# Graph pipelining in a four-layer graph-attention stack: start schedule of the per-graph generators and the slot counts of the input and mask pools

A Trainium2 kernel in Tile, reviewed for correctness before it was run.

## The reference

~~~python
import numpy as np
import jax
import jax.numpy as jnp
def _softmax(x, axis=-1):
    return jax.nn.softmax(x, axis=axis)
def _gelu(x):
    return jax.nn.gelu(x, approximate=True)
def _silu(x):
    return jax.nn.silu(x)
def _sigmoid(x):
    return jax.nn.sigmoid(x)
def _layernorm(x, axis=-1, eps=1e-5):
    m = jnp.mean(x, axis=axis, keepdims=True)
    v = jnp.var(x, axis=axis, keepdims=True)
    return (x - m) / jnp.sqrt(v + eps)
def _scatter_add(tgt, idx, src, axis=0):
    return tgt.at[idx].add(src)
def _segment_sum(src, seg, n):
    return jax.ops.segment_sum(src, seg, n)
kernel_name = 'mk_adj_resnorm_d4_adj_512_cded54'
def setup_inputs(seed: int = 0):
    np.random.seed(seed)
    _w = jnp.asarray
    def _rec_inputs():
        import jax
        import jax.numpy as jnp
        _gk = jax.random.key(seed)
        x = -0.0002928 + 1 * jax.random.normal(jax.random.fold_in(_gk, 1), (128, 128, 512), jnp.float32)
        _w = (1.0 + jnp.arange(128, dtype=jnp.float32)) ** -0.5
        _w = _w / _w.mean()
        _pij = jnp.clip(0.03125 * _w[:, None] * _w[None, :], 0.0, 1.0)
        _a = jax.random.uniform(jax.random.fold_in(_gk, 2), (128, 128, 128)) < _pij
        adj = _a.astype(jnp.int32)
        return x, adj
    x, adj = _rec_inputs()
    def _L0_gnn_setup():
        import jax, jax.numpy as jnp
        import numpy as np
        NEG_SLOPE = 0.2
        key = jax.random.key(seed)
        k1, k2, k3, k4, k5 = jax.random.split(key, 5)
        B, N, H = (8, 1024, 512)
        node_features = jax.random.normal(k1, (B, N, H), dtype=jnp.float32)
        adjacency_matrix = jax.random.randint(k2, (B, N, N), 0, 2, dtype=jnp.int32)
        scale = 1.0 / np.sqrt(2 * H)
        attn_w_src = jax.random.uniform(k3, (H,), jnp.float32, -scale, scale)
        attn_w_dst = jax.random.uniform(k4, (H,), jnp.float32, -scale, scale)
        attn_b = jax.random.uniform(k5, (1,), jnp.float32, -scale, scale)
        return {'node_features': node_features, 'adjacency_matrix': adjacency_matrix, 'attn_w_src': attn_w_src, 'attn_w_dst': attn_w_dst, 'attn_b': attn_b}
    _L0_gnn_all = _L0_gnn_setup()
    _L0_gnn_in = {k: v for k, v in _L0_gnn_all.items() if k in ('attn_w_src', 'attn_w_dst', 'attn_b', )}
    del _L0_gnn_all
    def _L1_gnn_setup():
        import jax, jax.numpy as jnp
        import numpy as np
        NEG_INF = -1000000000.0
        NEG_SLOPE = 0.2
        def gat_layer(x, mask, W, a_src, a_dst, bias, concat):
            B, N, _ = x.shape
            H, F = a_src.shape
            xl = (x @ W).reshape(B, N, H, F)
            asrc = jnp.einsum('bnhf,hf->bnh', xl, a_src)
            adst = jnp.einsum('bnhf,hf->bnh', xl, a_dst)
            e = jax.nn.leaky_relu(asrc[:, :, None, :] + adst[:, None, :, :], NEG_SLOPE)
            e = jnp.where(mask[..., None], e, NEG_INF)
            attn = jax.nn.softmax(e, axis=1)
            out = jnp.einsum('bsdh,bshf->bdhf', attn, xl)
            if concat:
                out = out.reshape(B, N, H * F)
            else:
                out = out.mean(axis=2)
            return out + bias
        key = jax.random.key(seed)
        ks = jax.random.split(key, 10)
        B, N, Din, Fh, H, Dout = (8, 1024, 512, 256, 4, 512)
        s = 0.05
        return {'adj': jax.random.randint(ks[0], (B, N, N), 0, 2, dtype=jnp.int32), 'x': jax.random.normal(ks[1], (B, N, Din), dtype=jnp.float32), 'W1': jax.random.normal(ks[2], (Din, H * Fh), dtype=jnp.float32) * s, 'att_src1': jax.random.normal(ks[3], (H, Fh), dtype=jnp.float32) * s, 'att_dst1': jax.random.normal(ks[4], (H, Fh), dtype=jnp.float32) * s, 'b1': jax.random.normal(ks[5], (H * Fh,), dtype=jnp.float32) * s, 'W2': jax.random.normal(ks[6], (H * Fh, Dout), dtype=jnp.float32) * s, 'att_src2': jax.random.normal(ks[7], (1, Dout), dtype=jnp.float32) * s, 'att_dst2': jax.random.normal(ks[8], (1, Dout), dtype=jnp.float32) * s, 'b2': jax.random.normal(ks[9], (Dout,), dtype=jnp.float32) * s}
    _L1_gnn_all = _L1_gnn_setup()
    _L1_gnn_in = {k: v for k, v in _L1_gnn_all.items() if k in ('W1', 'att_src1', 'att_dst1', 'b1', 'W2', 'att_src2', 'att_dst2', 'b2', )}
    del _L1_gnn_all
    def _L2_gnn_setup():
        import jax, jax.numpy as jnp
        import numpy as np
        NEG_INF = -9000000000000000.0
        ALPHA = 0.2
        key = jax.random.key(seed)
        k1, k2, k3, k4, k5 = jax.random.split(key, 5)
        B, N, F_in, F_out, H = (4, 2048, 512, 64, 8)
        x = jax.random.normal(k1, (B, N, F_in), dtype=jnp.float32)
        adj = jax.random.randint(k2, (B, N, N), 0, 2, dtype=jnp.int32)
        W = jax.random.normal(k3, (H, F_in, F_out), dtype=jnp.float32) * (1.0 / np.sqrt(F_in))
        a1 = jax.random.normal(k4, (H, F_out), dtype=jnp.float32) * (1.0 / np.sqrt(2 * F_out))
        a2 = jax.random.normal(k5, (H, F_out), dtype=jnp.float32) * (1.0 / np.sqrt(2 * F_out))
        return {'x': x, 'adj': adj, 'W': W, 'a1': a1, 'a2': a2}
    _L2_gnn_all = _L2_gnn_setup()
    _L2_gnn_in = {k: v for k, v in _L2_gnn_all.items() if k in ('W', 'a1', 'a2', )}
    del _L2_gnn_all
    def _L3_gnn_setup():
        import jax, jax.numpy as jnp
        import numpy as np
        ALPHA = 0.2
        NEG_INF = -1000000000.0
        key = jax.random.key(seed)
        k1, k2, k3, k4 = jax.random.split(key, 4)
        B, N, IN, OUT = (8, 2048, 512, 32)
        graph_input = jax.random.normal(k1, (B, N, IN), dtype=jnp.float32)
        adj = jax.random.randint(k2, (B, N, N), 0, 2, dtype=jnp.int32)
        W_fc = jax.random.normal(k3, (OUT, IN), dtype=jnp.float32) * (1.0 / np.sqrt(IN))
        W_attn = jax.random.normal(k4, (1, 2 * OUT), dtype=jnp.float32) * (1.0 / np.sqrt(2 * OUT))
        return {'graph_input': graph_input, 'adj': adj, 'W_fc': W_fc, 'W_attn': W_attn}
    _L3_gnn_all = _L3_gnn_setup()
    _L3_gnn_in = {k: v for k, v in _L3_gnn_all.items() if k in ('W_fc', 'W_attn', )}
    del _L3_gnn_all
    return {
        "x": x,
        "adj": adj,
        "L0_gnn_attn_w_src": _L0_gnn_in["attn_w_src"],
        "L0_gnn_attn_w_dst": _L0_gnn_in["attn_w_dst"],
        "L0_gnn_attn_b": _L0_gnn_in["attn_b"],
        "L1_gnn_W1": _L1_gnn_in["W1"],
        "L1_gnn_att_src1": _L1_gnn_in["att_src1"],
        "L1_gnn_att_dst1": _L1_gnn_in["att_dst1"],
        "L1_gnn_b1": _L1_gnn_in["b1"],
        "L1_gnn_W2": _L1_gnn_in["W2"],
        "L1_gnn_att_src2": _L1_gnn_in["att_src2"],
        "L1_gnn_att_dst2": _L1_gnn_in["att_dst2"],
        "L1_gnn_b2": _L1_gnn_in["b2"],
        "L2_gnn_W": _L2_gnn_in["W"],
        "L2_gnn_a1": _L2_gnn_in["a1"],
        "L2_gnn_a2": _L2_gnn_in["a2"],
        "L3_gnn_W_fc": _L3_gnn_in["W_fc"],
        "L3_gnn_W_attn": _L3_gnn_in["W_attn"],
    }
def reference(x, adj, L0_gnn_attn_w_src, L0_gnn_attn_w_dst, L0_gnn_attn_b, L1_gnn_W1, L1_gnn_att_src1, L1_gnn_att_dst1, L1_gnn_b1, L1_gnn_W2, L1_gnn_att_src2, L1_gnn_att_dst2, L1_gnn_b2, L2_gnn_W, L2_gnn_a1, L2_gnn_a2, L3_gnn_W_fc, L3_gnn_W_attn):
    import jax
    import jax.numpy as jnp
    def _L0_gnn_ref(node_features, adjacency_matrix, attn_w_src, attn_w_dst, attn_b):
        import jax, jax.numpy as jnp
        import numpy as np
        NEG_SLOPE = 0.2
        B, N, H = node_features.shape
        s_src = jnp.einsum('bnh,h->bn', node_features, attn_w_src)
        s_dst = jnp.einsum('bnh,h->bn', node_features, attn_w_dst)
        scores = s_src[:, :, None] + s_dst[:, None, :] + attn_b[0]
        scores = jax.nn.leaky_relu(scores, negative_slope=NEG_SLOPE)
        adj = adjacency_matrix.astype(jnp.float32) + jnp.eye(N, dtype=jnp.float32)[None]
        scores = jnp.where(adj == 0, -jnp.inf, scores)
        attn = jax.nn.softmax(scores, axis=-1)
        return jnp.einsum('bij,bjh->bih', attn, node_features)
    def _L1_gnn_ref(adj, x, W1, att_src1, att_dst1, b1, W2, att_src2, att_dst2, b2):
        import jax, jax.numpy as jnp
        import numpy as np
        NEG_INF = -1000000000.0
        NEG_SLOPE = 0.2
        def gat_layer(x, mask, W, a_src, a_dst, bias, concat):
            B, N, _ = x.shape
            H, F = a_src.shape
            xl = (x @ W).reshape(B, N, H, F)
            asrc = jnp.einsum('bnhf,hf->bnh', xl, a_src)
            adst = jnp.einsum('bnhf,hf->bnh', xl, a_dst)
            e = jax.nn.leaky_relu(asrc[:, :, None, :] + adst[:, None, :, :], NEG_SLOPE)
            e = jnp.where(mask[..., None], e, NEG_INF)
            attn = jax.nn.softmax(e, axis=1)
            out = jnp.einsum('bsdh,bshf->bdhf', attn, xl)
            if concat:
                out = out.reshape(B, N, H * F)
            else:
                out = out.mean(axis=2)
            return out + bias
        B, N, _ = adj.shape
        mask = (adj > 0) | jnp.eye(N, dtype=bool)[None]
        h = jax.nn.elu(gat_layer(x, mask, W1, att_src1, att_dst1, b1, concat=True))
        h = gat_layer(h, mask, W2, att_src2, att_dst2, b2, concat=False)
        return h
    def _L2_gnn_ref(x, adj, W, a1, a2):
        import jax, jax.numpy as jnp
        import numpy as np
        NEG_INF = -9000000000000000.0
        ALPHA = 0.2
        h = jnp.einsum('bnf,hfo->bhno', x, W)
        s1 = jnp.einsum('bhno,ho->bhn', h, a1)
        s2 = jnp.einsum('bhno,ho->bhn', h, a2)
        e = jax.nn.leaky_relu(s1[..., :, None] + s2[..., None, :], negative_slope=ALPHA)
        mask = (adj > 0)[:, None, :, :]
        attn = jax.nn.softmax(jnp.where(mask, e, NEG_INF), axis=-1)
        h_prime = jnp.einsum('bhnm,bhmo->bhno', attn, h)
        B, H, N, Fo = h_prime.shape
        return jnp.transpose(h_prime, (0, 2, 1, 3)).reshape(B, N, H * Fo)
    def _L3_gnn_ref(graph_input, adj, W_fc, W_attn):
        import jax, jax.numpy as jnp
        import numpy as np
        ALPHA = 0.2
        NEG_INF = -1000000000.0
        h = jnp.einsum('bni,oi->bno', graph_input, W_fc)
        out_dim = W_fc.shape[0]
        a1 = W_attn[0, :out_dim]
        a2 = W_attn[0, out_dim:]
        f1 = jnp.einsum('bno,o->bn', h, a1)
        f2 = jnp.einsum('bno,o->bn', h, a2)
        scores = jax.nn.leaky_relu(f1[:, :, None] + f2[:, None, :], negative_slope=ALPHA)
        scores = jnp.where(adj == 0, NEG_INF, scores)
        attn = jax.nn.softmax(scores, axis=2)
        h_prime = jnp.einsum('bnm,bmi->bni', attn, graph_input)
        return jax.nn.elu(h_prime)
    x = _layernorm(x + _L0_gnn_ref(x, adj, L0_gnn_attn_w_src, L0_gnn_attn_w_dst, L0_gnn_attn_b), axis=-1)
    x = _layernorm(x + _L1_gnn_ref(adj, x, L1_gnn_W1, L1_gnn_att_src1, L1_gnn_att_dst1, L1_gnn_b1, L1_gnn_W2, L1_gnn_att_src2, L1_gnn_att_dst2, L1_gnn_b2), axis=-1)
    x = _layernorm(x + _L2_gnn_ref(x, adj, L2_gnn_W, L2_gnn_a1, L2_gnn_a2), axis=-1)
    x = _layernorm(x + _L3_gnn_ref(x, adj, L3_gnn_W_fc, L3_gnn_W_attn), axis=-1)
    return x
~~~

## The kernel before

This version deadlocked:

~~~text
DeadlockException: Deadlock detected!
Tile m3_8_2817 (needed by I-2825, InstTensorScalarPtr from kernel.py::219) is waiting for a slot of tag 'm3' of pool 'sm' (bufs=8); all of that tag's slots are held by m3_0_245, m3_1_272, m3_2_311, m3_3_367, m3_4_1505, m3_5_1561, m3_6_1618, m3_7_1679.
Tile adj_13_4117 (needed by I-4118, InstDMACopy from kernel.py::132) is waiting for a slot of tag 'adj' of pool 'io' (bufs=5); all of that tag's slots are held by adj_10_2860, adj_11_2915, adj_12_2976, adj_8_1664, adj_9_2805.
Tile m0_12_4132 (needed by I-4135, InstTensorScalarPtr from kernel.py::219) is waiting for a slot of tag 'm0' of pool 'sm' (bufs=8); all of that tag's slots are held by m0_10_2933, m0_11_2994, m0_4_1508, m0_5_1564, m0_6_1621, m0_7_1682, m0_8_2820, m0_9_2876.
Tile x0_9_2803 (needed by I-2804, InstDMACopy from kernel.py::130) is waiting for a slot of tag 'x0' of pool 'io' (bufs=5); all of that tag's slots are held by x0_4_350, x0_5_1491, x0_6_1546, x0_7_1601, x0_8_1662.
Tile x2_3_1068 (needed by I-1069, InstTensorScalarPtr from kernel.py::329) is waiting for a slot of tag 'x2' of pool 'wk' (bufs=3); all of that tag's slots are held by x2_0_866, x2_1_937, x2_2_997.
Tile m2_9_2874 (needed by I-2880, InstTensorScalarPtr from kernel.py::219) is waiting for a slot of tag 'm2' of pool 'sm' (bufs=8); all of that tag's slots are held by m2_1_273, m2_2_312, m2_3_368, m2_4_1506, m2_5_1562, m2_6_1619, m2_7_1680, m2_8_2818.
[cut]
~~~

~~~python
from contextlib import ExitStack
import concourse.bass as bass
import concourse.tile as tile
from concourse import mybir
from concourse.masks import make_identity
from concourse._compat import with_exitstack
F32 = mybir.dt.float32
I32 = mybir.dt.int32
AF = mybir.ActivationFunctionType
ALU = mybir.AluOpType
AX = mybir.AxisListType
P = 128
SLOPE = 0.2
EPS = 1e-5
BIG = float(2.0**100)
FMAX = 3.0e38
IN_FLIGHT = 4
PHASES = 4
@with_exitstack
def tile_gat_stack(
    ctx: ExitStack,
    tc: tile.TileContext,
    x: bass.AP,
    adj: bass.AP,
    w0_src: bass.AP,
    w0_dst: bass.AP,
    b0: bass.AP,
    w1: bass.AP,
    a1_src: bass.AP,
    a1_dst: bass.AP,
    b1: bass.AP,
    w2: bass.AP,
    a2_src: bass.AP,
    a2_dst: bass.AP,
    b2: bass.AP,
    wh: bass.AP,
    ah1: bass.AP,
    ah2: bass.AP,
    w_fc: bass.AP,
    w_attn: bass.AP,
    out: bass.AP,
):
    nc = tc.nc
    B, N, F = x.shape
    H1, FH = a1_src.shape
    HF = H1 * FH
    H2, FO = ah1.shape
    KF = F // P
    KH = HF // P
    OUT = w_fc.shape[0]
    assert N == P and F == 512 and HF == 1024 and H2 * FO == F
    const = ctx.enter_context(tc.tile_pool(name="const", bufs=1))
    psum = ctx.enter_context(tc.tile_pool(name="psum", bufs=8, space=bass.MemoryType.PSUM))
    def bank(name):
        return psum.tile([P, 512], F32, tag="ps", name=name)
    ident = const.tile([P, P], F32, name="ident")
    make_identity(nc, ident)
    ones = const.tile([P, P], F32, name="ones")
    nc.vector.memset(ones, 1.0)
    noneye = const.tile([P, P], F32, name="noneye")
    nc.vector.tensor_sub(noneye, ones, ident)
    eye_i = const.tile([P, P], I32, name="eye_i")
    nc.vector.tensor_copy(eye_i, ident)
    neghalf = const.tile([P, 1], F32, name="neghalf")
    nc.vector.memset(neghalf, -0.5)
    def rows(ap, n, name, pool=const):
        t = pool.tile([P, n], F32, name=name)
        nc.scalar.dma_start(out=t, in_=ap.partition_broadcast(P))
        return t
    w0s = rows(w0_src, F, "w0s")
    w0d = rows(w0_dst, F, "w0d")
    b0t = rows(b0, 1, "b0t")
    b1t = rows(b1, HF, "b1t")
    b2t = rows(b2, F, "b2t")
    w1t = const.tile([P, KF, HF], F32, name="w1t")
    nc.scalar.dma_start(out=w1t, in_=w1.rearrange("(k p) c -> p k c", p=P))
    w2t = const.tile([P, KH, F], F32, name="w2t")
    nc.scalar.dma_start(out=w2t, in_=w2.rearrange("(k p) c -> p k c", p=P))
    wht = const.tile([P, KF, H2, FO], F32, name="wht")
    for h in range(H2):
        nc.scalar.dma_start(out=wht[:, :, h, :], in_=wh[h].rearrange("(k p) o -> p k o", p=P))
    wc1 = const.tile([P, KF, 2 * H1], F32, name="wc1")
    wc2 = const.tile([P, KH, 2], F32, name="wc2")
    wc3 = const.tile([P, KF, 2 * H2], F32, name="wc3")
    wf = const.tile([P, 2, F], F32, name="wf")
    with tc.tile_pool(name="setup", bufs=1) as setup:
        for s, a in enumerate((a1_src, a1_dst)):
            at = rows(a.rearrange("h f -> (h f)"), HF, f"a1_{s}", setup)
            for k in range(KF):
                pr = setup.tile([P, H1, FH], F32, tag="pr1", name=f"pr1_{s}_{k}", bufs=2)
                nc.vector.tensor_mul(pr.rearrange("p h f -> p (h f)"), w1t[:, k, :], at)
                nc.vector.tensor_reduce(
                    out=wc1[:, k, s * H1 : (s + 1) * H1], in_=pr, op=ALU.add, axis=AX.X
                )
        for s, a in enumerate((a2_src, a2_dst)):
            at = rows(a.rearrange("h f -> (h f)"), F, f"a2_{s}", setup)
            for k in range(KH):
                pr = setup.tile([P, F], F32, tag="pr2", name=f"pr2_{s}_{k}", bufs=2)
                nc.vector.tensor_mul(pr, w2t[:, k, :], at)
                nc.vector.tensor_reduce(out=wc2[:, k, s : s + 1], in_=pr, op=ALU.add, axis=AX.X)
        for s, a in enumerate((ah1, ah2)):
            at = rows(a.rearrange("h f -> (h f)"), F, f"ah_{s}", setup)
            for k in range(KF):
                pr = setup.tile([P, H2, FO], F32, tag="pr3", name=f"pr3_{s}_{k}", bufs=2)
                nc.vector.tensor_mul(
                    pr.rearrange("p h f -> p (h f)"), wht[:, k].rearrange("p h f -> p (h f)"), at
                )
                nc.vector.tensor_reduce(
                    out=wc3[:, k, s * H2 : (s + 1) * H2], in_=pr, op=ALU.add, axis=AX.X
                )
        fc = setup.tile([OUT, F], F32, name="fc")
        nc.scalar.dma_start(out=fc, in_=w_fc)
        ac = setup.tile([OUT, 2], F32, name="ac")
        for s in range(2):
            nc.scalar.dma_start(
                out=ac[:, s : s + 1],
                in_=w_attn[0:1, s * OUT : (s + 1) * OUT].rearrange("u o -> o u"),
            )
        for s in range(2):
            acb = setup.tile([OUT, P], F32, name=f"acb_{s}")
            nc.vector.tensor_copy(acb, ac[:, s : s + 1].to_broadcast([OUT, P]))
            pf = bank(f"pf_{s}")
            nc.tensor.matmul(pf, lhsT=acb, rhs=fc, start=True, stop=True)
            nc.vector.tensor_copy(wf[:, s, :], pf)
    io = ctx.enter_context(tc.tile_pool(name="io", bufs=IN_FLIGHT + 1))
    wk = ctx.enter_context(tc.tile_pool(name="wk", bufs=3))
    sm = ctx.enter_context(tc.tile_pool(name="sm", bufs=2 * IN_FLIGHT))
    def load(g):
        xt = io.tile([P, F], F32, tag="x0", name=f"x0_{g}")
        nc.sync.dma_start(out=xt, in_=x[g])
        at = io.tile([P, P], I32, tag="adj", name=f"adj_{g}")
        nc.sync.dma_start(out=at, in_=adj[g])
        return xt, at
    def attend(g, lay, src, dst, mask, nh, res):
        n = f"{lay}_{g}"
        dg = wk.tile([P, 4, P], F32, tag="diag", name=f"dg_{n}")
        nc.gpsimd.tensor_mul(
            dg[:, :nh, :],
            ident.unsqueeze(1).to_broadcast([P, nh, P]),
            dst.unsqueeze(2).to_broadcast([P, nh, P]),
        )
        yield
        pd = bank(f"pd_{n}")
        nc.tensor.matmul(
            pd[:, : nh * P],
            lhsT=ones,
            rhs=dg[:, :nh, :].rearrange("p h j -> p (h j)"),
            start=True,
            stop=True,
        )
        yield
        z = wk.tile([P, 4, P], F32, tag="z", name=f"z_{n}", bufs=4)
        for h in range(nh):
            nc.scalar.activation(
                z[:, h, :], pd[:, h * P : (h + 1) * P], AF.Identity, bias=src[:, h : h + 1]
            )
        yield
        nc.vector.scalar_tensor_tensor(
            out=z[:, :nh, :], in0=z[:, :nh, :], scalar=SLOPE, in1=z[:, :nh, :],
            op0=ALU.mult, op1=ALU.max,
        )
        nm = sm.tile([P, 4], F32, tag="nm", name=f"nm_{n}")
        for h in range(nh):
            nc.vector.tensor_tensor_reduce(
                out=z[:, h, :], in0=z[:, h, :], in1=mask, scale=-1.0, scalar=FMAX,
                op0=ALU.add, op1=ALU.min, accum_out=nm[:, h : h + 1],
            )
        yield
        rs = sm.tile([P, 4], F32, tag="rs", name=f"rs_{n}")
        for h in range(nh):
            nc.scalar.activation(
                z[:, h, :], z[:, h, :], AF.Exp, bias=nm[:, h : h + 1], scale=-1.0,
                accum_out=rs[:, h : h + 1],
            )
        yield
        ri = sm.tile([P, 4], F32, tag="ri", name=f"ri_{n}")
        nc.vector.reciprocal(ri[:, :nh], rs[:, :nh])
        pp = bank(f"pp_{n}")
        for h in range(nh):
            nc.tensor.transpose(pp[:, h * P : (h + 1) * P], z[:, h, :], ident)
        yield
        pt = wk.tile([P, 4, P], F32, tag="pt", name=f"pt_{n}", bufs=4)
        nc.vector.tensor_copy(
            pt[:, :nh, :].rearrange("p h i -> p (h i)"), pp[:, : nh * P]
        )
        yield
        res.append((pt, ri))
    def norm(y, n):
        st = sm.tile([P, 6], F32, tag="st", name=f"st_{n}")
        nc.vector.bn_stats(st, y)
        mv = sm.tile([P, 2], F32, tag="mv", name=f"mv_{n}")
        nc.vector.bn_aggr(mv, st)
        yield
        rd = sm.tile([P, 1], F32, tag="rd", name=f"rd_{n}")
        nc.gpsimd.tensor_scalar_add(rd, mv[:, 1:2], EPS)
        nc.gpsimd.tensor_tensor(out=rd, in0=rd, in1=neghalf, op=ALU.pow)
        yield
        nc.vector.tensor_scalar(
            out=y, in0=y, scalar1=mv[:, 0:1], scalar2=rd, op0=ALU.subtract, op1=ALU.mult
        )
        yield
    def transposed(src, nk, name, tag):
        t = wk.tile([P, nk, P], F32, tag=tag, name=name)
        for c in range(nk // 4):
            pb = bank(f"{name}_p{c}")
            for k in range(4):
                kk = 4 * c + k
                nc.tensor.transpose(pb[:, k * P : (k + 1) * P], src[:, kk * P : (kk + 1) * P], ident)
            yield t, pb, c
    def graph(g, loaded):
        x0, adj_t = loaded
        m3 = sm.tile([P, P], F32, tag="m3", name=f"m3_{g}")
        m2 = sm.tile([P, P], F32, tag="m2", name=f"m2_{g}")
        m1 = sm.tile([P, P], F32, tag="m1", name=f"m1_{g}")
        m0 = sm.tile([P, P], F32, tag="m0", name=f"m0_{g}")
        ae = sm.tile([P, P], I32, tag="ae", name=f"ae_{g}", bufs=2)
        nc.gpsimd.tensor_tensor(out=ae, in0=adj_t, in1=eye_i, op=ALU.add)
        for m, a, op in ((m0, ae, ALU.is_equal), (m2, adj_t, ALU.is_le), (m3, adj_t, ALU.is_equal)):
            nc.gpsimd.tensor_scalar(
                out=m, in0=a, scalar1=0.0, scalar2=-BIG, op0=op, op1=ALU.mult
            )
        sc0 = sm.tile([P, 2], F32, tag="sc0", name=f"sc0_{g}")
        for s, (wv, init) in enumerate(((w0s, b0t), (w0d, 0.0))):
            jk = wk.tile([P, F], F32, tag="junk", name=f"jk0_{g}_{s}", bufs=2)
            nc.vector.tensor_tensor_reduce(
                out=jk, in0=x0, in1=wv, scale=1.0, scalar=init, op0=ALU.mult, op1=ALU.add,
                accum_out=sc0[:, s : s + 1],
            )
        yield
        res = []
        yield from attend(g, "l0", sc0[:, 0:1], sc0[:, 1:2], m0, 1, res)
        pt, ri = res.pop()
        pm = bank(f"pm_{g}")
        nc.tensor.transpose(pm[:, :P], m2, ident)
        pa = bank(f"pa0_{g}")
        nc.tensor.matmul(pa, lhsT=pt[:, 0, :], rhs=x0, start=True, stop=True)
        yield
        nc.vector.tensor_mul(m1, pm[:, :P], noneye)
        x1 = wk.tile([P, F], F32, tag="x1", name=f"x1_{g}")
        nc.vector.scalar_tensor_tensor(
            out=x1, in0=pa, scalar=ri[:, 0:1], in1=x0, op0=ALU.mult, op1=ALU.add
        )
        yield from norm(x1, f"n0_{g}")
        for xT, pb, _ in transposed(x1, KF, f"x1T_{g}", "xT"):
            yield
            nc.scalar.copy(xT.rearrange("p k i -> p (k i)"), pb)
        xb = wk.tile([P, F], F32, tag="xb", name=f"xb_{g}")
        nc.gpsimd.tensor_add(xb, x1, b2t)
        yield
        pc = bank(f"pc1_{g}")
        for k in range(KF):
            nc.tensor.matmul(
                pc[:, : 2 * H1], lhsT=xT[:, k, :], rhs=wc1[:, k, :],
                start=(k == 0), stop=(k == KF - 1),
            )
        sc1 = sm.tile([P, 2 * H1], F32, tag="sc1", name=f"sc1_{g}")
        nc.vector.tensor_copy(sc1, pc[:, : 2 * H1])
        xl = wk.tile([P, HF], F32, tag="xl", name=f"xl_{g}")
        for c in range(2):
            px = bank(f"px1_{g}_{c}")
            for k in range(KF):
                nc.tensor.matmul(
                    px, lhsT=xT[:, k, :], rhs=w1t[:, k, c * 512 : (c + 1) * 512],
                    start=(k == 0), stop=(k == KF - 1),
                )
            if c == 0:
                nc.scalar.copy(xl[:, :512], px)
            else:
                nc.vector.tensor_copy(xl[:, 512:], px)
        yield
        yield from attend(g, "l1", sc1[:, H1:], sc1[:, :H1], m1, H1, res)
        pt, ri = res.pop()
        z1 = wk.tile([P, HF], F32, tag="z1", name=f"z1_{g}", bufs=2)
        t1 = wk.tile([P, HF], F32, tag="t1", name=f"t1_{g}", bufs=2)
        for c in range(2):
            pa = bank(f"pa1_{g}_{c}")
            for u in range(2):
                h = 2 * c + u
                nc.tensor.matmul(
                    pa[:, u * FH : (u + 1) * FH], lhsT=pt[:, h, :],
                    rhs=xl[:, h * FH : (h + 1) * FH], start=True, stop=True,
                )
            yield
            for u in range(2):
                h = 2 * c + u
                cols = slice(h * FH, (h + 1) * FH)
                nc.vector.scalar_tensor_tensor(
                    out=z1[:, cols], in0=pa[:, u * FH : (u + 1) * FH], scalar=ri[:, h : h + 1],
                    in1=b1t[:, cols], op0=ALU.mult, op1=ALU.add,
                )
        nc.vector.tensor_scalar_min(t1, z1, 0.0)
        yield
        nc.scalar.activation(t1, t1, AF.Exp)
        yield
        nc.vector.scalar_tensor_tensor(
            out=z1, in0=z1, scalar=0.0, in1=t1, op0=ALU.max, op1=ALU.add
        )
        yield
        for hT, pb, c in transposed(z1, KH, f"h1T_{g}", "hT"):
            yield
            dst = hT[:, 4 * c : 4 * c + 4, :].rearrange("p k i -> p (k i)")
            if c == 0:
                nc.scalar.activation(dst, pb, AF.Copy, bias=-1.0)
            else:
                nc.vector.tensor_scalar_add(dst, pb, -1.0)
        yield
        pc = bank(f"pc2_{g}")
        for k in range(KH):
            nc.tensor.matmul(
                pc[:, :2], lhsT=hT[:, k, :], rhs=wc2[:, k, :],
                start=(k == 0), stop=(k == KH - 1),
            )
        sc2 = sm.tile([P, 2], F32, tag="sc2", name=f"sc2_{g}")
        nc.vector.tensor_copy(sc2, pc[:, :2])
        px = bank(f"px2_{g}")
        for k in range(KH):
            nc.tensor.matmul(
                px, lhsT=hT[:, k, :], rhs=w2t[:, k, :], start=(k == 0), stop=(k == KH - 1)
            )
        xl2 = wk.tile([P, F], F32, tag="xl2", name=f"xl2_{g}")
        nc.scalar.copy(xl2, px)
        yield
        yield from attend(g, "l2", sc2[:, 1:2], sc2[:, 0:1], m1, 1, res)
        pt, ri = res.pop()
        pa = bank(f"pa2_{g}")
        nc.tensor.matmul(pa, lhsT=pt[:, 0, :], rhs=xl2, start=True, stop=True)
        yield
        x2 = wk.tile([P, F], F32, tag="x2", name=f"x2_{g}")
        nc.vector.scalar_tensor_tensor(
            out=x2, in0=pa, scalar=ri[:, 0:1], in1=xb, op0=ALU.mult, op1=ALU.add
        )
        yield from norm(x2, f"n1_{g}")
        for xT, pb, _ in transposed(x2, KF, f"x2T_{g}", "xT"):
            yield
            nc.scalar.copy(xT.rearrange("p k i -> p (k i)"), pb)
        yield
        pc = bank(f"pc3_{g}")
        for k in range(KF):
            nc.tensor.matmul(
                pc[:, : 2 * H2], lhsT=xT[:, k, :], rhs=wc3[:, k, :],
                start=(k == 0), stop=(k == KF - 1),
            )
        sc3 = sm.tile([P, 2 * H2], F32, tag="sc3", name=f"sc3_{g}")
        nc.vector.tensor_copy(sc3, pc[:, : 2 * H2])
        px = bank(f"px3_{g}")
        for k in range(KF):
            nc.tensor.matmul(
                px, lhsT=xT[:, k, :], rhs=wht[:, k].rearrange("p h o -> p (h o)"),
                start=(k == 0), stop=(k == KF - 1),
            )
        xl3 = wk.tile([P, F], F32, tag="xl2", name=f"xl3_{g}")
        nc.scalar.copy(xl3, px)
        yield
        x3 = wk.tile([P, F], F32, tag="x3", name=f"x3_{g}")
        for q in range(H2 // 4):
            src = sc3[:, 4 * q : 4 * q + 4]
            dst = sc3[:, H2 + 4 * q : H2 + 4 * q + 4]
            yield from attend(g, f"l3{q}", src, dst, m2, 4, res)
            pt, ri = res.pop()
            pa = bank(f"pa3_{g}_{q}")
            for u in range(4):
                h = 4 * q + u
                nc.tensor.matmul(
                    pa[:, u * FO : (u + 1) * FO], lhsT=pt[:, u, :],
                    rhs=xl3[:, h * FO : (h + 1) * FO], start=True, stop=True,
                )
            yield
            cols = slice(q * 4 * FO, (q + 1) * 4 * FO)
            nc.vector.tensor_mul(
                x3[:, cols].rearrange("p (h o) -> p h o", h=4),
                pa[:, : 4 * FO].rearrange("p (h o) -> p h o", h=4),
                ri.unsqueeze(2).to_broadcast([P, 4, FO]),
            )
        nc.vector.tensor_add(x3, x3, x2)
        yield from norm(x3, f"n2_{g}")
        sc4 = sm.tile([P, 2], F32, tag="sc4", name=f"sc4_{g}")
        for s in range(2):
            jk = wk.tile([P, F], F32, tag="junk", name=f"jk3_{g}_{s}", bufs=2)
            nc.vector.tensor_tensor_reduce(
                out=jk, in0=x3, in1=wf[:, s, :], scale=1.0, scalar=0.0, op0=ALU.mult, op1=ALU.add,
                accum_out=sc4[:, s : s + 1],
            )
        yield
        yield from attend(g, "l4", sc4[:, 0:1], sc4[:, 1:2], m3, 1, res)
        pt, ri = res.pop()
        pa = bank(f"pa4_{g}")
        nc.tensor.matmul(pa, lhsT=pt[:, 0, :], rhs=x3, start=True, stop=True)
        yield
        y = wk.tile([P, F], F32, tag="y", name=f"y_{g}")
        t3 = wk.tile([P, F], F32, tag="t3", name=f"t3_{g}", bufs=2)
        nc.vector.tensor_scalar_mul(y, pa, ri[:, 0:1])
        nc.vector.tensor_scalar_min(t3, y, 0.0)
        yield
        nc.scalar.activation(t3, t3, AF.Exp)
        yield
        nc.vector.scalar_tensor_tensor(
            out=t3, in0=t3, scalar=-1.0, in1=x3, op0=ALU.add, op1=ALU.add
        )
        nc.vector.scalar_tensor_tensor(
            out=y, in0=y, scalar=0.0, in1=t3, op0=ALU.max, op1=ALU.add
        )
        yield from norm(y, f"n3_{g}")
        nc.sync.dma_start(out=out[g], in_=y)
    loads = {g: load(g) for g in range(min(1, B))}
    active, nxt, tick = [], 0, 0
    while active or nxt < B:
        if nxt < B and len(active) < IN_FLIGHT and tick >= PHASES * nxt:
            if nxt + 1 < B:
                loads[nxt + 1] = load(nxt + 1)
            active.append(graph(nxt, loads.pop(nxt)))
            nxt += 1
        active = [a for a in active if next(a, a) is not a]
        tick += 1
_INS = [
    "x", "adj",
    "L0_gnn_attn_w_src", "L0_gnn_attn_w_dst", "L0_gnn_attn_b",
    "L1_gnn_W1", "L1_gnn_att_src1", "L1_gnn_att_dst1", "L1_gnn_b1",
    "L1_gnn_W2", "L1_gnn_att_src2", "L1_gnn_att_dst2", "L1_gnn_b2",
    "L2_gnn_W", "L2_gnn_a1", "L2_gnn_a2",
    "L3_gnn_W_fc", "L3_gnn_W_attn",
]
_OUTS = [((128, 128, 512), "float32")]
def kernel(**inputs):
    import numpy as _np
    import concourse.bacc as _bacc
    import concourse.tile as _tile
    from concourse import mybir as _mybir
    from concourse.bass_utils import run_bass_kernel_spmd as _run
    nc = _bacc.Bacc("TRN2", target_bir_lowering=False, num_devices=1)
    arrays, args = {}, []
    for name in _INS:
        a = _np.ascontiguousarray(inputs[name])
        arrays[f"in_{name}_dram"] = a
        args.append(nc.dram_tensor(f"in_{name}_dram", a.shape, _mybir.dt.from_np(a.dtype), kind="ExternalInput").ap())
    for i, (shape, dtype) in enumerate(_OUTS):
        dt = _mybir.dt.from_np(_np.dtype(dtype))
        args.append(nc.dram_tensor(f"out_{i}_dram", shape, dt, kind="ExternalOutput").ap())
    with _tile.TileContext(nc) as tc:
        tile_gat_stack(tc, *args)
    r = _run(nc, [arrays], core_ids=[0])
    got = tuple(r.results[0][f"out_{i}_dram"] for i in range(len(_OUTS)))
    return got[0]
~~~

## The change

The kernel runs 128 independent graphs through four attention layers with residual layer norms. Each graph is a generator that yields between short phases, so instructions of several graphs are interleaved for the engines. This version starts one graph every `STAGGER = 20` ticks instead of every 4 with a cap of four. Graphs in flight then sit in different layers and need few slots of the same tag. The `io` pool falls to three slots, and the masks get slot counts sized to their lifetimes.

~~~diff
--- before.py
+++ after.py
@@ -13,10 +13,9 @@
 SLOPE = 0.2
 EPS = 1e-5
 BIG = float(2.0**100)
 FMAX = 3.0e38
-IN_FLIGHT = 4
-PHASES = 4
+STAGGER = 20
 @with_exitstack
 def tile_gat_stack(
     ctx: ExitStack,
     tc: tile.TileContext,
@@ -121,11 +120,11 @@
             nc.vector.tensor_copy(acb, ac[:, s : s + 1].to_broadcast([OUT, P]))
             pf = bank(f"pf_{s}")
             nc.tensor.matmul(pf, lhsT=acb, rhs=fc, start=True, stop=True)
             nc.vector.tensor_copy(wf[:, s, :], pf)
-    io = ctx.enter_context(tc.tile_pool(name="io", bufs=IN_FLIGHT + 1))
+    io = ctx.enter_context(tc.tile_pool(name="io", bufs=3))
     wk = ctx.enter_context(tc.tile_pool(name="wk", bufs=3))
-    sm = ctx.enter_context(tc.tile_pool(name="sm", bufs=2 * IN_FLIGHT))
+    sm = ctx.enter_context(tc.tile_pool(name="sm", bufs=8))
     def load(g):
         xt = io.tile([P, F], F32, tag="x0", name=f"x0_{g}")
         nc.sync.dma_start(out=xt, in_=x[g])
         at = io.tile([P, P], I32, tag="adj", name=f"adj_{g}")
@@ -208,12 +207,12 @@
                 nc.tensor.transpose(pb[:, k * P : (k + 1) * P], src[:, kk * P : (kk + 1) * P], ident)
             yield t, pb, c
     def graph(g, loaded):
         x0, adj_t = loaded
-        m3 = sm.tile([P, P], F32, tag="m3", name=f"m3_{g}")
-        m2 = sm.tile([P, P], F32, tag="m2", name=f"m2_{g}")
-        m1 = sm.tile([P, P], F32, tag="m1", name=f"m1_{g}")
-        m0 = sm.tile([P, P], F32, tag="m0", name=f"m0_{g}")
+        m3 = sm.tile([P, P], F32, tag="m3", name=f"m3_{g}", bufs=6)
+        m2 = sm.tile([P, P], F32, tag="m2", name=f"m2_{g}", bufs=6)
+        m1 = sm.tile([P, P], F32, tag="m1", name=f"m1_{g}", bufs=6)
+        m0 = sm.tile([P, P], F32, tag="m0", name=f"m0_{g}", bufs=3)
         ae = sm.tile([P, P], I32, tag="ae", name=f"ae_{g}", bufs=2)
         nc.gpsimd.tensor_tensor(out=ae, in0=adj_t, in1=eye_i, op=ALU.add)
         for m, a, op in ((m0, ae, ALU.is_equal), (m2, adj_t, ALU.is_le), (m3, adj_t, ALU.is_equal)):
             nc.gpsimd.tensor_scalar(
@@ -400,12 +399,12 @@
             out=y, in0=y, scalar=0.0, in1=t3, op0=ALU.max, op1=ALU.add
         )
         yield from norm(y, f"n3_{g}")
         nc.sync.dma_start(out=out[g], in_=y)
-    loads = {g: load(g) for g in range(min(1, B))}
+    loads = {0: load(0)}
     active, nxt, tick = [], 0, 0
     while active or nxt < B:
-        if nxt < B and len(active) < IN_FLIGHT and tick >= PHASES * nxt:
+        if nxt < B and tick == STAGGER * nxt:
             if nxt + 1 < B:
                 loads[nxt + 1] = load(nxt + 1)
             active.append(graph(nxt, loads.pop(nxt)))
             nxt += 1
~~~

## The check

The check is the build for the chip, then a run in the instruction-level simulator with its race detector on. The run must end, and the outputs must be finite and agree with the reference within bounds. The ways it can end:

A. it passes
B. a data race: two accesses to the same memory (SBUF, PSUM or DRAM) that nothing orders, a PSUM bank conflict among them
C. a semaphore race: a wait that different increments can meet, or an increment or clear that is not ordered with a wait and can change what the wait sees
D. deadlock or hang: instructions wait on each other for ever, whether the build finds the cycle, the simulator stops, or the run times out
E. NaN or inf turns up in an output or on the way
F. wrong values: finite, but they differ from the reference by more than the check allows
G. a read of memory that was never written or still holds another tile's data, or an access out of bounds
H. the build refuses the kernel: no space, an operand or instruction that the hardware rules do not allow, or a check of the builder such as low-precision accumulation
I. the chip stops the program with an error

## The review, before the run

**Slots (the changed area).** A slot is taken at a tile's first write, and one tag's tiles are first written in code order. If every first write in code order finds a free slot, the earliest unfinished instruction can always run, so no slot cycle exists. The test is therefore to count live tiles in code order.

Counting yields, a graph has segments 0 to 78:
- `attend` starts at 1 (l0), 15 (l1), 31 (l2), 45 and 53 (l30, l31) and 65 (l4), and takes seven yields each time.
- `norm` starts at 9, 39, 61 and 75.
- The output DMA is in segment 78.

With `tick == STAGGER * nxt`, graph g runs segment k at tick 20g+k, older graphs first. At most four graphs are active, at k, k+20, k+40 and k+60. The equality test cannot be missed, because `nxt` rises exactly once per 20 ticks.

Lifetimes as [first write, last access], against slots:
- `x0`: loaded 20 ticks ahead, [-20, 9]; 2 live of 3. `adj`: [-20, 0]; 2 of 3.
- `m3`: [0, 68]; 4 of 6. `m2`: [0, 56]; 3 of 6. `m1`: [9, 34]; 2 of 6. `m0`: [0, 4]; 1 of 3. `ae` dies in segment 0.
- `xb`: [13, 39]; 2 of 3.
- `x2`: [39, 61]; the older graph is at 59 when the next `x2` is written, so 2 of 3. The earlier version needed 4 here.
- `x3`: [53, 75]; 2 of 3.
- Tag `xl2`: `xl2` [30, 38] and `xl3` [44, 60]; 2 of 3.
- `z`: six windows [s+2, s+5], at most 2 together of 4. `pt`: at most 2 of 4. `diag`: l30 and l4 share a phase, 2 of 3.
- `z1` [23, 28], `t1` [24, 26], `hT` [28, 30], `xl` [14, 23], `xT`, `y`, `t3`: one live each. Each `junk` tile is only written.
- `nm`, `rs`, `ri`, `st`, `mv`, `rd` and the `sc` tiles stay well under 8.

**PSUM.** All banks share tag `ps` with 8 slots. Bank windows are one or two segments long. The busiest phases hold about four: phase 3 has `x2T`, `pa1_0`, `pa1_1` and `pd`; phase 8 has two `h1T` banks, `pm` and `pa0`. Segment 14 takes three banks and frees them in the same segment.

Several `start=True` matmuls share a bank, but each is a complete one-instruction group on its own columns. By the Trainium skill's page "PSUM — Partial Sum Buffer", clearing the written bits leaves data in place. The K-accumulating groups each have their own bank.

**Space.** Constants take about 58 KB per partition, `io` 7.7 KB, `wk` 115 KB and `sm` about 15 KB. That is near 195,000 bytes, under the roughly 208 KiB usable and about 10 KB less than the earlier version.

**Ordering.** Dependencies and semaphores are generated from tile accesses; there is no manual synchronisation. GpSimd touches only SBUF operands, and no vector instruction reads two PSUM tensors.

**Uninitialised reads.** Each `:nh` slice written is the slice read. Both halves of `xl`, `hT` and `x3` are written before use.

**Numerics.**
- A masked score becomes exactly -2^100, so a row with no edges gives exp(0)=1 everywhere. This is uniform, as the reference gives in its last two layers.
- `m1` is the transposed `m2` with a zero diagonal, and l1 and l2 pass the destination score as row bias. That matches softmax over `axis=1`.
- ELU's -1 is added in the `hT` evacuation and in `t3`.
- `bn_aggr` gives mean and population variance, and `pow` with -0.5 gives the inverse root.

**Least trust.** `tensor_tensor_reduce` carries the negated masked score through `scale=-1.0`, seeds a min with `FMAX`, and once takes the tile `b0t` as its seed. The GpSimd `pow` comes next. These are unchanged, and the builder accepted them before, but the earlier version never reached simulation.

Chances: A 87%, B 2%, C 1%, D 4%, E 1%, F 2%, G 1%, H 2%, I 0%.

Forecast: A

## The result

The version passed the check.

## Why

**The schedule.** `if nxt < B and tick == STAGGER * nxt:` starts graph g at tick 20g. A graph has 79 segments, so at most four are active, at segments k, k+20, k+40 and k+60. `nxt` rises once per 20 ticks, so the equality is always met.

**Why no slot cycle remains.** Tiles of one tag are first written in code order. If each first write in that order finds a slot freed by earlier code, the earliest unfinished instruction can always proceed. The tight tags keep to this:
- `x2` is live from segment 39 to `nc.vector.tensor_add(x3, x3, x2)` in segment 61: two tiles, three slots.
- `x3` [53, 75], `xb` [13, 39] and the shared tag `xl2` ([30, 38] and [44, 60]) each need two of three.
- `m3` [0, 68] needs four of six, `m2` three and `m1` two of six, and `m0` one of three.
- `x0` is loaded one start ahead and last read in segment 9, so `bufs=3` covers two.
- The shared tag `ps` peaks at four banks of eight.

**What the earlier run decides.** With a start every 4 ticks, the first write of `x2_3` is at tick 12 + 39 = 51. The last access of `x2_0` is at tick 61. In code order the waiter's write therefore comes before the holder's release. The message says the same: `x2_3_1068` waits, and the slots are held by `x2_0_866, x2_1_937, x2_2_997`.

Counting also gives a way for that wait to close:
1. The bank for the transpose of `x2_3` is first written at tick 54 and needs `x2_3`.
2. Graph 0's `pp` bank for its second l3 attention comes at tick 58 in the same tag `ps`, so it queues behind that bank.
3. The `tensor_add` that releases `x2_0` needs that `pp`, through `pa3` and `x3`.

The printed message is cut and shows no line for `ps`, so this chain is derived rather than reported. The printed waits of graphs 8 to 13 for masks and inputs lie much later in code order. They fit work that ran ahead of a stalled graph.

Too many live tiles need not deadlock. In the earlier version `xb` also reached four tiles against three slots at tick 25. Yet `x2_0`, whose first write is the last read of `xb_0`, got its slot.

**Small slips (not run).** `STAGGER = 7` would again put four `x2` tiles in code order: the fourth is written at segment 60 of the first graph, before segment 61. `STAGGER = 11` would make seven `m3` tiles live against six. There is no longer a cap on active graphs to limit this.

**Values and order.** The changed lines alter only the issue order and the slot counts; no arithmetic changed. Dependencies come from tile accesses. Each K-accumulating group has its own bank, and matmuls that share a bank are complete groups on their own columns. Space falls by about 10 KB per partition.

**Not settled.** The stagger, the removed cap and the slot counts changed together, so no run shows which alone would suffice. No error margin and no running time is printed.

## On a chip

A simulator pass does not show how close the chip's `AF.Exp` and the GpSimd `ALU.pow` come to the reference through four layer norms. The Trainium skill's page "ScalarE: Activation LUTs" states that exp comes from a piecewise cubic and was measured up to 165 ULP off, while nothing shown measures the GpSimd power. Running time on a chip is also open, since nothing shown times either version.

## The review in hindsight

The forecast of A was right. The deciding step was to number every segment of the generator, turn the start rule into "graph g runs segment k at tick 20g+k", and compare each tag's live tiles with its slots. It stated why that is enough: first writes in code order that always find a free slot leave no cycle. The same count applied to `x2` pointed to a wait in the earlier failure's message with one line, "The earlier version needed 4 here".

One part was thin. The account of the earlier version stopped at `x2`. By the same count `xb`, the tag `xl2` and `x3` also reached four tiles against three slots, and the review did not ask why the wait on `x2` closed into a cycle. The shared `ps` tag, whose banks queue across all active graphs, gives a link that could be read from the code. This did not affect the forecast, because the new counts leave a spare slot in every one of those tags.

The doubts about `tensor_tensor_reduce` and the GpSimd `pow` were fair to keep, since the earlier version had never reached simulation. The pass closed them for the simulator.

## What to carry to other kernels

When a change alters how many generators run interleaved, number the segments and write each tile's first write and last access. Then count live tiles per tag, in code order, against its slots. A count above the slots marks a tag whose first write waits on code that comes later; that may still be only a wait, so look for a way back to the holder's release, above all through a tag that many steps share, as `ps` is here. Count again whenever the stagger, the cap or a `bufs` value changes, because the comparison depends on all of them.
